# A change to a kernel

A Trainium2 kernel in raw Bass. Each change is traced through the code before it is run; then its result is given, and at the end why.

## The inputs

From the reference program:

~~~python
kernel_name = 'mk_cond_resid_d4_seqx_r8_8d15ba'
~~~

The reference program's inputs, by name, type and shape:

~~~text
x: float32 [128, 32, 128]
cond_1024: float32 [128, 128]
L0_cond_W_f: float32 [128, 128]
L0_cond_b_f: float32 [128]
L0_cond_W_i: float32 [128, 128]
L0_cond_b_i: float32 [128]
L0_cond_W_h: float32 [128, 128]
L0_cond_b_h: float32 [128]
L1_cond_W_router: float32 [8, 256]
L1_cond_router_bias: float32 [8]
L1_cond_s_w1: float32 [2, 256, 128]
L1_cond_s_w3: float32 [2, 256, 128]
L1_cond_s_w2: float32 [2, 128, 256]
L1_cond_r_w1: float32 [8, 128, 128]
L1_cond_r_w2: float32 [8, 128, 128]
L2_cond_weight: float32 [128, 128]
L3_cond_base_layer: float32 [128, 128]
L3_cond_w1: float32 [128, 128]
L3_cond_b1: float32 [128]
L3_cond_w2: float32 [128, 2048]
L3_cond_b2: float32 [2048]
L3_cond_ln_g: float32 [128]
L3_cond_ln_b: float32 [128]
~~~

## The kernel

This version passes the check below. Parts that the changes do not touch are left out, as marked.

~~~python
from contextlib import ExitStack
import concourse.bass as bass
from concourse import mybir
F32 = mybir.dt.float32
F32R = mybir.dt.float32r
BF16 = mybir.dt.bfloat16
ALU = mybir.AluOpType
ACT = mybir.ActivationFunctionType
AX_X = mybir.AxisListType.X
P = 128
B, S = 128, 32
N = B * S
NE, NS = 8, 4
# ... lines 14 to 18 left out
BANK = 512
T = 1024
NT = N // T
TB = T // S
PAD = S + 1
NK = NS + NE
NTT = N // P
GP = B // 16
V_BF, V_BI, V_BH, V_LNG, V_LNB, V_B1, V_B2 = 0, 1, 2, 3, 4, 5, 6
V_COLS = V_B2 + 2 * RANK
FIRST_USES = ["ae"]
# ... lines 30 to 37 stand in the diff
PAIRS = 3
assert len(FIRST_USES) % PAIRS == 0 and len(LOOP_USES) % PAIRS == 0
def place(uses, before):
    return {name: (i % PAIRS, before + i // PAIRS) for i, name in enumerate(uses)}
FIRST_BASE = NT
LOOP_BASE = FIRST_BASE + len(FIRST_USES) // PAIRS
# ... lines 44 to 51 stand in the diff
assert all((k in POOL_FIRST) == (k in POOL_LOOP) for k in range(NK - 3, NK))
ROUTES = ((0, T // P), (T // P, NTT))
def build(nc, xT, w0, w1, w2, w3, cond, condT, wr, vec, rbias, outT):
    with ExitStack() as ctx:
        def sb(name, shape, dt=F32):
            return ctx.enter_context(nc.sbuf_tensor(name, shape, dt))
        def sem(name):
            return ctx.enter_context(nc.semaphore(name))
        X = sb("X", [P, N])
# ... lines 61 to 66 left out
        m_hi = sb("m_hi", [P, T], F32R)
        m_lo = sb("m_lo", [P, T], F32R)
        n_hi = sb("n_hi", [P, T], F32R)
        n_lo = sb("n_lo", [P, T], F32R)
        h_hi = sb("h_hi", [P, 3, T], F32R)
        h_lo = sb("h_lo", [P, 3, T], F32R)
        w0_raw = sb("w0_raw", [P, 3 * P])
        w0_hi = sb("w0_hi", [P, 3 * P], F32R)
        w0_lo = sb("w0_lo", [P, 3 * P], F32R)
        W1C = (3 * NS + 2 * NE) * P
        w1_hi = sb("w1_hi", [P, W1C], F32R)
        w1_lo = sb("w1_lo", [P, W1C], F32R)
        w2_raw = sb("w2_raw", [P, 2 * P])
        w2_hi = sb("w2_hi", [P, 2 * P], F32R)
        w2_lo = sb("w2_lo", [P, 2 * P], F32R)
# ... lines 82 to 84 left out
        wr_sb = sb("wr_sb", [P, 2 * NE])
        vec_sb = sb("vec_sb", [P, V_COLS])
# ... lines 87 to 91 left out
        own = sb("own", [P, 16, S])
# ... lines 93 to 106 left out
        ysT = sb("ysT", [P, B])
        ysq = sb("ysq", [P, B])
        wsq = sb("wsq", [P, P])
        dT = sb("dT", [P, B])
        xab_hi = sb("xab_hi", [P, 4 * P], F32R)
        xab_lo = sb("xab_lo", [P, 4 * P], F32R)
        Lflat = L[:, :, :].rearrange("p b s -> p (b s)")
        w1_raw = Lflat[:, 0:W1C]
# ... lines 115 to 135 left out
        x2, x3, um = (Fb[:, i * T:(i + 1) * T] for i in range(1, 4))
        y, xm = (Gb[:, i * T:(i + 1) * T] for i in range(1, 3))
        assert B * RANK == T
        pair = [ctx.enter_context(nc.psum_tensor(f"pair{i}", [P, T], F32)) for i in range(PAIRS)]
        acc = ctx.enter_context(nc.psum_tensor("acc", [P, T], F32))
        d_ps = acc[:, T - B:T]
        cl_ps = acc[:, 0:NE]
# ... lines 143 to 149 stand in the diff
        x_rounded, x_split = sem("x_rounded"), sem("x_split")
        filled = [sem(f"pair_filled{i}") for i in range(PAIRS)]
        drained = [sem(f"pair_drained{i}") for i in range(PAIRS)]
        gate_sum = sem("gate_sum")
        log_sum, recip_sum = sem("log_sum"), sem("recip_sum")
        f_normed, info_ready, last_info = sem("f_normed"), sem("info_ready"), sem("last_info")
        scaled_later, x_initial = sem("scaled_later"), sem("x_initial")
        log_ret, log_cum, log_diff = sem("log_ret"), sem("log_cum"), sem("log_diff")
        scaling, exp_cum = sem("scaling"), sem("exp_cum")
        scaled_info, init_part = sem("scaled_info"), sem("init_part")
        hidden, x_first, x1_ready = sem("hidden"), sem("x_first"), sem("x1_ready")
        consts, ident_ready, zeros = sem("consts"), sem("ident_ready"), sem("zeros")
        const_step, tile_mask, fourth_ready = sem("const_step"), sem("tile_mask"), sem("fourth_ready")
        ln_stats, ln_var, ln_log, ln_rs, ln_out = (sem(f"ln{i}") for i in range(5))
        mod_in, d_full, d_log, d_ready = sem("mod_in"), sem("d_full"), sem("d_log"), sem("d_ready")
        cl_full, cl_spread = sem("cl_full"), sem("cl_spread")
        logits_full, logits_exp = sem("logits_full"), sem("logits_exp")
        route_step, gates_split = sem("route_step"), sem("gates_split")
        hid_hi, hid_lo_v, hid_lo_pool = sem("hid_hi"), sem("hid_lo_v"), sem("hid_lo_pool")
        chunk_done = sem("chunk_done")
        x2_ready, xm_ready, xm_hi, xm_lo = sem("x2_ready"), sem("xm_ready"), sem("xm_hi"), sem("xm_lo")
        mod_mul, x3_ready, x3_hi, x3_lo = sem("mod_mul"), sem("x3_ready"), sem("x3_hi"), sem("x3_lo")
        um_hi, um_lo = sem("um_hi"), sem("um_lo")
        x1_hi, x1_lo = sem("x1_hi"), sem("x1_lo")
        xab_rounded, xab_split = sem("xab_rounded"), sem("xab_split")
        y_free, y_out = sem("y_free"), sem("y_out")
        def cols(buf, j, n):
            return buf[:, bass.ds(j * n, n)] if not isinstance(j, int) else buf[:, j * n:(j + 1) * n]
        def by_batch(ap):
            return ap.rearrange("p (b s) -> p b s", s=S)
        def per_batch(tab, j, nb):
            return cols(tab, j, nb).unsqueeze(2).to_broadcast([P, nb, S])
        def at(j):
            return FIRST if isinstance(j, int) and j == 0 else LOOP
        def turn(uses, j, name):
            s, n = uses[name]
            return s, (n + 1 + j * LOOP_TURNS if uses is LOOP else n + 1)
        def wait_filled(eng, uses, j, name):
            s, n = turn(uses, j, name)
            eng.wait_ge(filled[s], n)
            return pair[s], drained[s]
        def wait_drained(eng, uses, j, name):
            s, n = turn(uses, j, name)
            eng.wait_ge(drained[s], n)
        def take_pair(pe, uses, j, name):
            s, n = turn(uses, j, name)
            pe.wait_ge(drained[s], n - 1)
            return pair[s], filled[s]
        def on_pool(j, k):
            return k in (POOL_FIRST if isinstance(j, int) and j == 0 else POOL_LOOP)
        def wait_hidden_low(eng, j, k):
            pool_makes = on_pool(j, k)
            def made(chunks):
                return sum(1 for c in chunks if (c in POOL_FIRST) == pool_makes)
            if isinstance(j, int) and j == 0:
                n = made(range(k + 1))
            else:
                per = sum(1 for c in range(NK) if (c in POOL_LOOP) == pool_makes)
                own_tile = sum(1 for c in range(k + 1) if (c in POOL_LOOP) == pool_makes)
                n = j * per + (made(range(NK)) - per + own_tile)
            eng.wait_ge(hid_lo_pool if pool_makes else hid_lo_v, n)
        def split_hidden(eng, engine, j, k):
            n = j * NK + k
            eng.wait_ge(hid_hi, n + 1)
            if not (isinstance(n, int) and n < 3):
                eng.wait_ge(chunk_done, n - 2)
            engine.tensor_tensor(h_lo[:, k % 3, :], act[k % 3], h_hi[:, k % 3, :].bitcast(F32),
                                 ALU.subtract).then_inc(hid_lo_pool if on_pool(j, k) else hid_lo_v, 1)
        block = ctx.enter_context(nc.Block())
# ... lines 219 to 232 stand in the diff
                wait_drained(sp, uses, at_j, "last")
                sp.dma_start(cols(outT, j, T), y).then_inc(y_out, 16)
                sp.wait_ge(y_out, 16 * j + 16)
                sp.sem_inc(y_free, 1)
            with sp.Fori(1, NT) as j:
                store(LOOP, j, j - 1)
            store(LAST, 0, NT - 1)
            sp.wait_ge(y_out, 16 * NT)
        @block.gpsimd
        def _(pool):
            pool.dma_start(rb_sb[:, :], rbias.partition_broadcast(P)).then_inc(rbias_in, 16)
            nc.gpsimd.memset(ident[:, :], 0.0).then_inc(const_step, 1)
            nc.gpsimd.memset(scan_L[:, :, :], 1.0).then_inc(const_step, 1)
            nc.gpsimd.memset(scan_H[:, :, :], 1.0).then_inc(const_step, 1)
            nc.gpsimd.memset(of_tile[:, :], 1.0).then_inc(tile_mask, 1)
# ... lines 248 to 253 left out
            nc.gpsimd.memset(own[:, :, :], 1.0).then_inc(const_step, 1)
# ... lines 255 to 257 left out
            for e in range(NE):
                last = nc.gpsimd.memset(rank_e[:, e:e + 1], float(NE - e))
            last.then_inc(const_step, 1)
# ... lines 261 to 265 left out
            nc.gpsimd.affine_select(out=own[:, :, :], in_=own[:, :, :], compare_op=ALU.is_ge, fill=0.0,
                                    base=0, pattern=[[-RANK, 16], [0, S]], channel_multiplier=1).then_inc(const_step, 1)
            pool.wait_ge(const_step, 9)
            nc.gpsimd.affine_select(out=own[:, :, :], in_=own[:, :, :], compare_op=ALU.is_ge, fill=0.0,
                                    base=RANK - 1, pattern=[[RANK, 16], [0, S]],
                                    channel_multiplier=-1).then_inc(consts, 1)
            for q in range(3):
                nc.gpsimd.affine_select(out=sel[:, :, :], in_=sel[:, :, :], compare_op=ALU.not_equal, fill=1.0,
                                        base=-NE * q, pattern=[[-1, NE], [0, P]],
                                        channel_multiplier=1).then_inc(const_step, 1)
# ... lines 276 to 285 stand in the diff
                nc.gpsimd.tensor_tensor(cols(Fb, t, T), cols(Fb, t, T), cols(Gb, t, T),
                                        ALU.mult).then_inc(f_normed, 1)
            def new_info(t):
                pool.wait_ge(recip_sum, t + 1)
                nc.gpsimd.tensor_tensor(cols(Cb, t, T), cols(Cb, t, T), cols(Gb, t, T),
                                        ALU.mult).then_inc(last_info, 1)
            def weigh(t):
                pool.wait_ge(scaling, t + 1)
                nc.gpsimd.tensor_tensor(cols(Cb, t, T), cols(Cb, t, T), cols(Gb, t, T),
                                        ALU.mult).then_inc(scaled_later, 1)
            def add_initial(t):
                pool.wait_ge(init_part, t + 1)
                nc.gpsimd.tensor_tensor(cols(X, t, T), cols(X, t, T), cols(Fb, t, T), ALU.add).then_inc(x_initial, 1)
            def initial(t):
# ... lines 300 to 306 stand in the diff
            initial(0)
            normalise(3)
            new_info(3)
            for t in range(1, NT):
# ... lines 311 to 318 left out
            with pool.Fori(1, NT) as j:
                for k in POOL_LOOP:
                    split_hidden(pool, nc.gpsimd, j, k)
        @block.scalar
        def _(a):
            a.dma_start(cols(X, 0, T), cols(xT, 0, T)).then_inc(x_in[0], 16)
# ... lines 325 to 331 stand in the diff
                                     bias=vec_sb[:, V_BF:V_BF + 1]).then_inc(drained[0], 1)
                a.wait_ge(filled[1], j + 1)
                nc.scalar.activation(cols(Gb, j, T), pair[1][:, :], ACT.Sigmoid,
                                     bias=vec_sb[:, V_BI:V_BI + 1]).then_inc(drained[1], 1)
            slots = [xs_hi, n_hi]
            def round_x(t):
                a.wait_ge(x_in[t], 16)
                if t >= 2:
                    a.wait_ge(filled[2], t - 1)
                nc.scalar.copy(slots[t % 2][:, :], cols(X, t, T)).then_inc(x_rounded, 1)
            round_x(0)
            for t in range(NT):
# ... lines 344 to 352 stand in the diff
            a.wait_ge(const_step, 8)
            a.preload_act_table_set("natural_log_exp_and_others")
            def reciprocal(t):
                a.wait_ge(gate_sum, t + 1)
# ... lines 357 to 375 left out
            nc.scalar.activation(dT[:, :], d_ps, ACT.Ln, bias=eps_c[:, 0:1]).then_inc(d_log, 1)
# ... lines 377 to 379 left out
            nc.scalar.activation(dT[:, :], dT[:, :], ACT.Exp, scale=-0.5).then_inc(d_ready, 1)
# ... lines 381 to 387 left out
            nc.scalar.copy(xs_hi[:, :], cols(X, 0, T)).then_inc(x1_hi, 1)
# ... lines 389 to 394 left out
            def activate(j, k):
# ... lines 396 to 398 left out
                elif not isinstance(j, int):
                    wait_hidden_low(a, j - 1, k - 3 + NK)
                nc.scalar.activation(act[k % 3], ps[:, :], ACT.Silu if k < NS else ACT.Gelu).then_inc(read, 1)
            def round_hidden(n, k, uses, j):
                wait_drained(a, uses, j, f"g{k}")
                if not (isinstance(n, int) and n < 3):
                    a.wait_ge(chunk_done, n - 2)
                nc.scalar.copy(h_hi[:, k % 3, :], act[k % 3]).then_inc(hid_hi, 1)
            def round_input(j):
                wait_filled(a, LOOP, j - 1, f"z{NK - 1}")
                a.wait_ge(x1_ready, NT)
                nc.scalar.copy(xs_hi[:, :], cols(X, j, T)).then_inc(x1_hi, 1)
            def round_mod(j):
                a.wait_ge(xm_ready, j + 1)
                nc.scalar.copy(m_hi[:, :], xm).then_inc(xm_hi, 1)
            def round_x3(j):
# ... lines 415 to 424 stand in the diff
                wait_drained(a, uses, j, "rank")
                nc.scalar.copy(m_hi[:, :], um).then_inc(um_hi, 1)
            def copy_gates(i):
                ps, read = wait_filled(a, FIRST, 0, f"gates_{i}")
                nc.scalar.copy(cols(gT, i, T), ps[:, :].bitcast(BF16)[0:3 * NE, 0:T]).then_inc(read, 1)
            for k in range(NK):
# ... lines 431 to 433 left out
                if k == 3:
                    ps, read = wait_filled(a, FIRST, 0, "h")
                    nc.scalar.activation(hT[:, :], ps[:, 0:B], ACT.Gelu,
                                         bias=vec_sb[:, V_B1:V_B1 + 1]).then_inc(read, 1)
                    copy_gates(0)
                if k in (4, 5, 6):
                    ps, read = wait_filled(a, FIRST, 0, f"logits_{k - 3}")
                    e = logits_1.rearrange("p (t n) -> p t n", t=NT - 1)[:, k - 4, :]
                    nc.scalar.copy(e, ps[:, 0:T // P * NE]).then_inc(read, 1)
                if k == 6:
                    for t in range(1, NT):
                        wait_drained(a, FIRST, 0, f"logits_{t}")
# ... lines 446 to 455 stand in the diff
                    if k == MOD_AT - 1:
                        round_mod(j - 1)
                    if k == MOD_AT + 1:
# ... lines 459 to 466 stand in the diff
            round_um(LAST, 0)
        @block.vector
        def _(v):
            v.wait_ge(w0_rounded, 1)
# ... lines 471 to 477 stand in the diff
                v.wait_ge(mod_in, 1)
                nc.vector.tensor_tensor(ysq[:, :], ysT[:, :], ysT[:, :], ALU.mult).then_inc(mod_in, 1)
                v.wait_ge(cond_in, 16)
                nc.vector.bn_stats(st6[:, :], cond_sb[:, :]).then_inc(ln_stats, 1)
                v.wait_ge(ln_stats, 1)
                nc.vector.bn_aggr(mv[:, :], st6[:, :]).then_inc(ln_var, 1)
            def gates(j):
                v.wait_ge(filled[2], j + 1)
                v.wait_ge(drained[1], j + 1)
                nc.vector.scalar_tensor_tensor(out=cols(Cb, j, T), in0=pair[2][:, :],
                                               scalar=vec_sb[:, V_BH:V_BH + 1], in1=cols(Gb, j, T),
                                               op0=ALU.add, op1=ALU.mult).then_inc(drained[2], 1)
                nc.vector.scalar_tensor_tensor(out=cols(Gb, j, T), in0=cols(Fb, j, T), scalar=EPS,
                                               in1=cols(Gb, j, T), op0=ALU.add, op1=ALU.add).then_inc(gate_sum, 1)
            slots = [(xs_hi, xs_lo), (n_hi, n_lo)]
            def split_x(t):
                hi, lo = slots[t % 2]
                v.wait_ge(x_rounded, t + 1)
                if t >= 2:
                    v.wait_ge(filled[2], t - 1)
                nc.vector.tensor_tensor(lo[:, :], cols(X, t, T), hi[:, :].bitcast(F32),
                                        ALU.subtract).then_inc(x_split, 1)
            split_x(0)
# ... lines 501 to 509 stand in the diff
            v.wait_ge(ident_ready, 1)
            nc.vector.tensor_reduce(fourth[:, :], ident[:, :].rearrange("p (t q) -> p q t", q=BT), AX_X,
                                    ALU.add).then_inc(fourth_ready, 1)
            v.wait_ge(fourth_ready, 1)
            nc.vector.tensor_copy(quarter[:, :, :],
                                  fourth[:, :].unsqueeze(2).to_broadcast([P, BT, S])).then_inc(cl_spread, 1)
            v.wait_ge(tile_mask, 3)
            v.wait_ge(cl_full, 1)
            nc.vector.tensor_tensor(cl_sb[:, :, :], cl_ps.unsqueeze(1).to_broadcast([P, NTT, NE]),
                                    of_tile[:, :].unsqueeze(2).to_broadcast([P, NTT, NE]),
                                    ALU.mult).then_inc(cl_spread, 1)
            def new_info(t):
                v.wait_ge(recip_sum, t + 1)
                nc.vector.tensor_tensor(cols(Cb, t, T), cols(Cb, t, T), cols(Gb, t, T),
                                        ALU.mult).then_inc(info_ready, 1)
            def cumulate(t):
                flat = Lflat[:, t * TB * PAD:(t + 1) * TB * PAD]
                v.wait_ge(log_ret, t + 1)
                nc.vector.tensor_tensor_scan(flat, scan_L[:, :, :].rearrange("p b s -> p (b s)"), flat, 0.0,
                                             ALU.mult, ALU.add).then_inc(log_cum, 1)
# ... lines 530 to 535 left out
                nc.vector.tensor_tensor(by_batch(cols(Gb, t, T)),
                                        L[:, t * TB:(t + 1) * TB, S:PAD].to_broadcast([P, TB, S]),
                                        L[:, t * TB:(t + 1) * TB, 0:S], ALU.subtract).then_inc(log_diff, 1)
            def weigh(t):
                v.wait_ge(scaling, t + 1)
                nc.vector.tensor_tensor(cols(Cb, t, T), cols(Cb, t, T), cols(Gb, t, T),
                                        ALU.mult).then_inc(scaled_info, 1)
            def accumulate(t):
# ... lines 544 to 547 left out
                nc.vector.tensor_tensor_scan(cols(Gb, t, T), scan_H[:, :, :].rearrange("p b s -> p (b s)"),
                                             cols(Cb, t, T), 0.0, ALU.mult, ALU.add).then_inc(hidden, 1)
# ... lines 550 to 631 left out
            def second_residual(j):
                v.wait_ge(chunk_done, j * NK + NK)
                nc.vector.scalar_tensor_tensor(out=x2, in0=acc[:, :], scalar=0.25, in1=cols(X, j, T),
                                               op0=ALU.mult, op1=ALU.add).then_inc(x2_ready, 1)
                v.wait_ge(x2_ready, j + 1)
                nc.vector.tensor_tensor(by_batch(xm), by_batch(x2), per_batch(ysT, j, TB),
                                        ALU.mult).then_inc(xm_ready, 1)
            def split_mod(j):
                v.wait_ge(xm_hi, j + 1)
                nc.vector.tensor_tensor(m_lo[:, :], xm, m_hi[:, :].bitcast(F32), ALU.subtract).then_inc(xm_lo, 1)
            def third_residual(uses, at_j, j):
                ps, read = wait_filled(v, uses, at_j, "mod")
                nc.vector.tensor_tensor(by_batch(x3), by_batch(ps[:, :]), per_batch(dT, j, TB),
                                        ALU.mult).then_inc(read, 1)
                wait_drained(v, uses, at_j, "mod")
                nc.vector.tensor_tensor(x3, x3, x2, ALU.add).then_inc(x3_ready, 1)
            def split_x3(j):
                v.wait_ge(x3_hi, j + 1)
                nc.vector.tensor_tensor(n_lo[:, :], x3, n_hi[:, :].bitcast(F32), ALU.subtract).then_inc(x3_lo, 1)
# ... lines 651 to 656 left out
            def mask_rank(uses, at_j):
                ps, read = wait_filled(v, uses, at_j, "rank")
                nc.vector.tensor_tensor(um.rearrange("p (g n) -> p g n", g=2),
                                        ps[:, :].rearrange("p (g n) -> p g n", g=2),
                                        own[:, :, :].rearrange("p b s -> p (b s)").unsqueeze(1)
                                        .to_broadcast([P, 2, BANK]), ALU.mult).then_inc(read, 1)
            def split_um(j):
                v.wait_ge(um_hi, j + 1)
                nc.vector.tensor_tensor(m_lo[:, :], um, m_hi[:, :].bitcast(F32), ALU.subtract).then_inc(um_lo, 1)
            def last_residual(uses, at_j, j):
                ps, read = wait_filled(v, uses, at_j, "last")
                v.wait_ge(y_free, j + 1)
                nc.vector.tensor_tensor(y, ps[:, :], x3, ALU.add).then_inc(read, 1)
            def generated(name, dst, col):
                ps, read = wait_filled(v, FIRST, 0, name)
                nc.vector.tensor_tensor(dst.rearrange("p (b r) -> p r b", r=RANK),
                                        ps[:, :].rearrange("p (r b) -> p r b", r=RANK),
                                        vec_sb[:, col:col + RANK].unsqueeze(2).to_broadcast([P, RANK, B]),
                                        ALU.add).then_inc(read, 1)
            v.wait_ge(rbias_in, 16)
# ... lines 677 to 680 left out
            for k in range(NK):
# ... lines 682 to 696 left out
                if k == 8:
                    generated("xb", XB, V_B2 + RANK)
                    route_gates(routes[1])
                if k == 9:
# ... lines 701 to 707 stand in the diff
                split_input(j)
                for k in range(NK):
                    multiply(j, k)
                    if k == 0:
                        split_hidden(v, nc.vector, j - 1, NK - 1)
# ... lines 713 to 718 left out
                    if k == MOD_AT:
                        third_residual(LOOP, j, j - 1)
                    if k == RANK_AT - 1:
                        split_x3(j - 1)
                        split_layers(j - 1)
                    if k == RANK_AT:
                        mask_rank(LOOP, j)
                    if k == LAST_AT - 1:
                        split_um(j - 1)
                    if k == LAST_AT:
                        last_residual(LOOP, j, j - 1)
            split_hidden(v, nc.vector, NT - 1, NK - 1)
            second_residual(NT - 1)
            split_mod(NT - 1)
            third_residual(LAST, 0, NT - 1)
            split_x3(NT - 1)
            split_layers(NT - 1)
            mask_rank(LAST, 0)
            split_um(NT - 1)
            last_residual(LAST, 0, NT - 1)
        @block.tensor
        def _(pe):
            def product(ps, w_hi, w_lo, x_hi, x_lo, first=True, last=True, before_lo=None, before_last=None):
                for w, x in ((w_hi, x_hi), (w_lo, x_hi), (w_hi, x_lo)):
                    if x is x_lo and before_lo is not None:
                        before_lo()
                    for h in range(2):
                        if x is x_lo and h == 1 and before_last is not None:
                            before_last()
                        c = slice(h * BANK, (h + 1) * BANK)
                        mm = nc.tensor.matmul(ps[:, c], w, x[:, c], start=first and w is w_hi and x is x_hi,
                                              stop=last and x is x_lo)
                return mm
            pe.wait_ge(w0_rounded, 1)
# ... lines 753 to 764 stand in the diff
            pe.wait_ge(ln_out, 1)
            pe.wait_ge(ident_ready, 1)
            ps, full = take_pair(pe, FIRST, 0, "ae")
            nc.tensor.transpose(ps[:, 0:P], xn[:, :], ident[:, :]).then_inc(full, 1)
# ... lines 769 to 781 left out
            def w1_of(i):
                return w1_hi[:, i * P:(i + 1) * P], w1_lo[:, i * P:(i + 1) * P]
            def fill(j, k):
# ... lines 785 to 794 left out
                product(ps, hi, lo, xs_hi, xs_lo, before_lo=split_done, before_last=second_free).then_inc(full, 1)
                s, _ = turn(at(j), j, f"g{k}")
                ps, full = pair[s], filled[s]
                if k < NS:
                    take_pair(pe, at(j), j, f"g{k}")
                    hi, lo = w1_of(NS + k)
                    product(ps, hi, lo, xs_hi, xs_lo).then_inc(full, 1)
                else:
                    if isinstance(j, int) and k == NS:
                        wait_drained(pe, FIRST, 0, "gates_0")
# ... lines 805 to 813 left out
            def collect(j, k):
                n = j * NK + k
                hi, lo = w1_of(2 * NS + k if k < NS else 3 * NS + NE + k - NS)
                pe.wait_ge(hid_hi, n + 1)
                mm = product(acc, hi, lo, h_hi[:, k % 3, :], h_lo[:, k % 3, :], first=(k == 0), last=(k == NK - 1),
                             before_lo=lambda: wait_hidden_low(pe, j, k))
                mm.then_inc(chunk_done, 1)
# ... lines 821 to 835 left out
            def modulated(uses, at_j, j):
                ps, full = take_pair(pe, uses, at_j, "mod")
                pe.wait_ge(xm_hi, j + 1)
                product(ps, w2_hi[:, 0:P], w2_lo[:, 0:P], m_hi, m_lo,
                        before_lo=lambda: pe.wait_ge(xm_lo, j + 1)).then_inc(full, 1)
            def rank_products(uses, at_j, j):
                ps, full = take_pair(pe, uses, at_j, "rank")
                pe.wait_ge(xab_split, 2 * j + 2)
                pe.wait_ge(x3_hi, j + 1)
                for w, x in ((xab_hi, n_hi), (xab_lo, n_hi), (xab_hi, n_lo)):
                    if x is n_lo:
                        pe.wait_ge(x3_lo, j + 1)
                    for g in range(2):
                        c = slice(g * BANK, (g + 1) * BANK)
                        mm = nc.tensor.matmul(ps[:, c], w[:, g * P:(g + 1) * P], x[:, c],
                                              start=(w is xab_hi and x is n_hi), stop=x is n_lo)
                mm.then_inc(full, 1)
            def last_products(uses, at_j, j):
                ps, full = take_pair(pe, uses, at_j, "last")
                product(ps, w2_hi[:, P:2 * P], w2_lo[:, P:2 * P], n_hi, n_lo, last=False)
                pe.wait_ge(um_hi, j + 1)
                for w, x in ((xab_hi, m_hi), (xab_lo, m_hi), (xab_hi, m_lo)):
                    if x is m_lo:
                        pe.wait_ge(um_lo, j + 1)
                    for g in range(2):
                        c = slice(g * BANK, (g + 1) * BANK)
# ... lines 862 to 868 stand in the diff
                if k == 0:
                    pe.wait_ge(logits_exp, 1)
                if k >= 2:
                    collect(0, k - 2)
                if k == 3:
                    wait_drained(pe, FIRST, 0, "ae")
                    pe.wait_ge(w3_in, 16)
                    ps, full = take_pair(pe, FIRST, 0, "h")
# ... lines 877 to 880 left out
                if k in (4, 5, 6):
                    ps, full = take_pair(pe, FIRST, 0, f"logits_{k - 3}")
                    route(k - 3, ps[:, 0:T // P * NE]).then_inc(full, 1)
                if k == 7:
                    wait_drained(pe, FIRST, 0, "h")
# ... lines 886 to 888 left out
                if k == 9:
                    ps, full = take_pair(pe, FIRST, 0, "xbT")
                    wait_drained(pe, FIRST, 0, "xb")
                    for g in range(GP):
                        mm = nc.tensor.transpose(ps[:, g * P:(g + 1) * P], XB[:, g * P:(g + 1) * P], ident[:, :])
                    mm.then_inc(full, 1)
                if k == 10:
# ... lines 896 to 901 stand in the diff
                    fill(j, k)
                    if k == 2:
                        pe.wait_ge(x2_ready, j)
                    if k < 2:
                        collect(j - 1, k - 2 + NK)
                    else:
                        collect(j, k - 2)
                    if k == MOD_AT:
                        modulated(LOOP, j, j - 1)
                    if k == RANK_AT:
                        rank_products(LOOP, j, j - 1)
                    if k == LAST_AT:
                        last_products(LOOP, j, j - 1)
            collect(NT - 1, NK - 2)
            collect(NT - 1, NK - 1)
            modulated(LAST, 0, NT - 1)
            rank_products(LAST, 0, NT - 1)
            last_products(LAST, 0, NT - 1)
def kernel(x, cond_1024, L0_cond_W_f, L0_cond_b_f, L0_cond_W_i, L0_cond_b_i, L0_cond_W_h, L0_cond_b_h,
           L1_cond_W_router, L1_cond_router_bias, L1_cond_s_w1, L1_cond_s_w3, L1_cond_s_w2, L1_cond_r_w1,
           L1_cond_r_w2, L2_cond_weight, L3_cond_base_layer, L3_cond_w1, L3_cond_b1, L3_cond_w2, L3_cond_b2,
           L3_cond_ln_g, L3_cond_ln_b):
    import numpy as np
    import concourse.bacc as bacc
    from concourse.bass_utils import run_bass_kernel_spmd
# ... lines 927 to 952 left out
    out = nc.dram_tensor("outT", (P, N), F32, kind="ExternalOutput").ap()
# ... lines 954 to 956 left out
~~~

## The check

Each version is built for the chip and then run in the instruction-level simulator with its race detector on. The run must end, and the outputs must be finite and agree with the reference within bounds. A version can fail by a data race, a semaphore race, a deadlock, NaN or inf, wrong values, a read of memory that it has not written, or a refusal by the build. The simulator fills memory that was never written with NaN and refuses most reads of bytes that still belong to an earlier tile.

## Change 1, to the kernel above

~~~diff
--- before.py
+++ after.py
@@ -30,8 +30,8 @@
 for _k in range(NK):
     FIRST_USES += [f"z{_k}", f"g{_k}"] + {3: ["h", "gates_0"], 4: ["logits_1"], 5: ["logits_2"],
                                           6: ["logits_3"], 7: ["xa"], 8: ["xb"], 9: ["xbT"],
-                                          10: ["gates_1", "gates_2", "gates_3"]}.get(_k, [])
-MOD_AT, RANK_AT, LAST_AT = 3, 6, 9
+                                          10: ["gates_1", "gates_2"], 11: ["gates_3"]}.get(_k, [])
+MOD_AT, RANK_AT, LAST_AT = 3, 6, 11
 LOOP_USES = [u for k in range(NK) for u in [f"z{k}", f"g{k}"] + {MOD_AT: ["mod"], RANK_AT: ["rank"],
                                                                  LAST_AT: ["last"]}.get(k, [])]
 LAST_USES = ["mod", "rank", "last"]
@@ -44,8 +44,7 @@
 LOOP_TURNS = len(LOOP_USES) // PAIRS
 FIRST = place(FIRST_USES, FIRST_BASE)
 LOOP = place(LOOP_USES, LOOP_BASE - LOOP_TURNS)
-assert all(FIRST[f"{w}{NK - 1}"][0] == LOOP[f"{w}{NK - 1}"][0] and LOOP[f"{w}{NK - 1}"][1] + 1 == LOOP_BASE
-           for w in "zg")
+assert all(FIRST[f"{w}{NK - 1}"] == LOOP[f"{w}{NK - 1}"] for w in "zg")
 LAST = place(LAST_USES, LOOP_BASE + LOOP_TURNS * (NT - 1))
 POOL_FIRST = (1, 2, 3, 4, 5, 6, 7, 8, 9)
 POOL_LOOP = (1, 3, 5, 7, 9)
@@ -143,7 +142,7 @@
         logits_0 = acc[:, BANK:BANK + T // P * NE]
         w0_in, w1_in, w2_in, w3_in = sem("w0_in"), sem("w1_in"), sem("w2_in"), sem("w3_in")
         x_in = [sem(f"x_in{t}") for t in range(NT)]
-        cond_in, small_in, rbias_in = sem("cond_in"), sem("small_in"), sem("rbias_in")
+        cond_in, vec_in, small_in, rbias_in = sem("cond_in"), sem("vec_in"), sem("small_in"), sem("rbias_in")
         w0_rounded, w0_split = sem("w0_rounded"), sem("w0_split")
         w1_rounded, w1_split = sem("w1_rounded"), sem("w1_split")
         w2_rounded, w2_split = sem("w2_rounded"), sem("w2_split")
@@ -219,14 +218,15 @@
         @block.sync
         def _(sp):
             sp.dma_start(w0_raw[:, :], w0).then_inc(w0_in, 16)
-            sp.dma_start(vec_sb[:, :], vec).then_inc(small_in, 16)
-            for t in range(1, NT):
-                sp.dma_start(cols(X, t, T), cols(xT, t, T)).then_inc(x_in[t], 16)
+            sp.dma_start(vec_sb[:, :], vec).then_inc(vec_in, 16)
+            sp.dma_start(cols(X, 1, T), cols(xT, 1, T)).then_inc(x_in[1], 16)
+            sp.dma_start(cols(X, 2, T), cols(xT, 2, T)).then_inc(x_in[2], 16)
+            sp.dma_start(w1_raw, w1).then_inc(w1_in, 16)
+            sp.dma_start(cols(X, 3, T), cols(xT, 3, T)).then_inc(x_in[3], 16)
             sp.dma_start(condT_sb[:, :], condT).then_inc(small_in, 16)
             sp.dma_start(wr_sb[:, :], wr).then_inc(small_in, 16)
             sp.dma_start(cond_sb[:, :], cond).then_inc(cond_in, 16)
             sp.dma_start(w2_raw[:, :], w2).then_inc(w2_in, 16)
-            sp.dma_start(w1_raw, w1).then_inc(w1_in, 16)
             sp.dma_start(w3_sb[:, :], w3).then_inc(w3_in, 16)
             sp.sem_inc(y_free, 1)
             def store(uses, at_j, j):
@@ -276,10 +276,12 @@
                 pool.wait_ge(const_step, 10 + q)
             pool.wait_ge(ident_ready, 1)
             nc.gpsimd.tensor_copy(identb[:, :], ident[:, :]).then_inc(consts, 1)
-            pool.wait_ge(w1_rounded, 1)
-            nc.gpsimd.tensor_tensor(w1_lo[:, :], w1_raw, w1_hi[:, :].bitcast(F32),
-                                    ALU.subtract).then_inc(w1_split, 1)
-            pool.wait_ge(w1_split, 1)
+            for h in range(2):
+                c = slice(h * W1C // 2, (h + 1) * W1C // 2)
+                pool.wait_ge(w1_rounded, h + 1)
+                nc.gpsimd.tensor_tensor(w1_lo[:, c], w1_raw[:, c], w1_hi[:, c].bitcast(F32),
+                                        ALU.subtract).then_inc(w1_split, 1)
+            pool.wait_ge(w1_split, 2)
             nc.gpsimd.memset(L[:, :, 0:1], 0.0).then_inc(zeros, 1)
             def normalise(t):
                 pool.wait_ge(recip_sum, t + 1)
@@ -300,7 +302,7 @@
                 pool.wait_ge(exp_cum, t + 1)
                 nc.gpsimd.tensor_tensor(by_batch(cols(Fb, t, T)), by_batch(cols(Fb, t, T)),
                                         per_batch(condT_sb, t, TB), ALU.mult).then_inc(init_part, 1)
-            pool.wait_ge(small_in, 16 * 3)
+            pool.wait_ge(small_in, 16 * 2)
             normalise(0)
             normalise(1)
             normalise(2)
@@ -325,7 +327,7 @@
             a.preload_act_table_set("sigmoid_and_others")
             a.wait_ge(w0_in, 16)
             nc.scalar.copy(w0_hi[:, :], w0_raw[:, :]).then_inc(w0_rounded, 1)
-            a.wait_ge(small_in, 16 * 3)
+            a.wait_ge(vec_in, 16)
             def gates(j):
                 a.wait_ge(filled[0], j + 1)
                 nc.scalar.activation(cols(Fb, j, T), pair[0][:, :], ACT.Sigmoid,
@@ -344,9 +346,10 @@
                 if t + 1 < NT:
                     round_x(t + 1)
                 gates(t)
-                if t == 1:
+                if t >= 1 and t < 3:
+                    c = slice((t - 1) * W1C // 2, t * W1C // 2)
                     a.wait_ge(w1_in, 16)
-                    nc.scalar.copy(w1_hi[:, :], w1_raw).then_inc(w1_rounded, 1)
+                    nc.scalar.copy(w1_hi[:, c], w1_raw[:, c]).then_inc(w1_rounded, 1)
             a.wait_ge(w2_in, 16)
             nc.scalar.copy(w2_hi[:, :], w2_raw[:, :]).then_inc(w2_rounded, 1)
             a.wait_ge(consts, 4)
@@ -415,10 +418,7 @@
                 a.wait_ge(x3_ready, j + 1)
                 nc.scalar.copy(n_hi[:, :], x3).then_inc(x3_hi, 1)
             def round_layers(j):
-                if isinstance(j, int) and j == 0:
-                    wait_drained(a, FIRST, 0, "xbT")
-                else:
-                    wait_filled(a, LOOP, j, "last")
+                wait_filled(a, LOOP, j, "last")
                 nc.scalar.copy(xab_hi[:, 0:2 * P], cols(XA, j, 2 * P)).then_inc(xab_rounded, 1)
                 nc.scalar.copy(xab_hi[:, 2 * P:4 * P], cols(XBT, j, 2 * P)).then_inc(xab_rounded, 1)
             def round_um(uses, j):
@@ -446,10 +446,12 @@
                     nc.scalar.activation(logits_1, logits_1, ACT.Exp, scale=-1.0).then_inc(logits_exp, 1)
                 if k == 10:
                     copy_gates(1)
+                if k == 11:
                     copy_gates(2)
-            round_layers(0)
+            wait_drained(a, FIRST, 0, "xbT")
             with a.Fori(1, NT) as j:
                 round_input(j)
+                a.preload_act_table_set("silu_and_others")
                 for k in range(NK):
                     activate(j, k)
                     round_hidden(j * NK + k - 1, (k - 1) % NK, LOOP, j - 1 if k == 0 else j)
@@ -459,8 +461,10 @@
                         round_x3(j - 1)
                     if k == RANK_AT + 1:
                         round_um(LOOP, j)
-                    if k == 11:
-                        round_layers(j)
+                    if k == 1:
+                        round_layers(j - 1)
+                    if k == NS - 1:
+                        a.preload_act_table_set("gelu_and_others")
             round_hidden(NT * NK - 1, NK - 1, LOOP, NT - 1)
             round_mod(NT - 1)
             round_x3(NT - 1)
@@ -471,7 +475,7 @@
             nc.vector.tensor_tensor(w0_lo[:, :], w0_raw[:, :], w0_hi[:, :].bitcast(F32),
                                     ALU.subtract).then_inc(w0_split, 1)
             def modulation():
-                v.wait_ge(small_in, 16 * 3)
+                v.wait_ge(small_in, 16 * 2)
                 v.wait_ge(w2_in, 16)
                 nc.vector.tensor_scalar(ysT[:, :], condT_sb[:, :], float(P) ** -0.5, None, ALU.mult).then_inc(mod_in, 1)
                 nc.vector.tensor_tensor(wsq[:, :], w2_raw[:, 0:P], w2_raw[:, 0:P], ALU.mult).then_inc(mod_in, 1)
@@ -501,9 +505,8 @@
             for t in range(NT):
                 if t + 1 < NT:
                     split_x(t + 1)
-                if t == 0:
-                    modulation()
                 gates(t)
+            modulation()
             v.wait_ge(w2_rounded, 1)
             nc.vector.tensor_tensor(w2_lo[:, :], w2_raw[:, :], w2_hi[:, :].bitcast(F32),
                                     ALU.subtract).then_inc(w2_split, 1)
@@ -701,7 +704,7 @@
                     ps, read = wait_filled(v, FIRST, 0, "xbT")
                     nc.vector.tensor_copy(XBT, ps[:, :]).then_inc(read, 1)
                     split_gates(routes[1])
-                if k == 10:
+                if k == 11:
                     ps, read = wait_filled(v, FIRST, 0, "gates_3")
                     nc.vector.tensor_copy(cols(gT, 3, T), ps[:, :].bitcast(BF16)[0:3 * NE, 0:T]).then_inc(read, 1)
             with v.Fori(1, NT) as j:
@@ -753,12 +756,13 @@
             pe.wait_ge(w0_split, 1)
             slots = [(xs_hi, xs_lo), (n_hi, n_lo)]
             for t in range(NT):
-                pe.wait_ge(x_split, t + 1)
+                pe.wait_ge(x_rounded, t + 1)
                 for m in range(3):
                     if t >= 1:
                         pe.wait_ge(drained[m], t)
                     w = slice(m * P, (m + 1) * P)
-                    product(pair[m], w0_hi[:, w], w0_lo[:, w], *slots[t % 2]).then_inc(filled[m], 1)
+                    product(pair[m], w0_hi[:, w], w0_lo[:, w], *slots[t % 2],
+                            before_lo=lambda: pe.wait_ge(x_split, t + 1)).then_inc(filled[m], 1)
             nc.tensor.matmul(cl_ps, condT_sb[:, :], wr_sb[:, NE:2 * NE], start=True, stop=True).then_inc(cl_full, 1)
             pe.wait_ge(mod_in, 3)
             nc.tensor.matmul(d_ps, wsq[:, :], ysq[:, :], start=True, stop=True).then_inc(d_full, 1)
@@ -862,7 +866,7 @@
                         mm = nc.tensor.matmul(ps[:, c], w[:, (2 + g) * P:(3 + g) * P], x[:, c],
                                               start=False, stop=x is m_lo)
                 mm.then_inc(full, 1)
-            pe.wait_ge(w1_split, 1)
+            pe.wait_ge(w1_split, 2)
             pe.wait_ge(w2_split, 1)
             for k in range(NK):
                 fill(0, k)
@@ -896,6 +900,7 @@
                     pe.wait_ge(gates_split, 2)
                     transpose_gates(1)
                     transpose_gates(2)
+                if k == 11:
                     transpose_gates(3)
             with pe.Fori(1, NT) as j:
                 for k in range(NK):
~~~

### Trace

1. Hunks in order.
   - `FIRST_USES`: `gates_3` moves to k = 11. `LAST_AT` goes from 9 to 11.
   - The layout assert becomes full equality of slot and count.
   - New semaphore `vec_in`.
   - Sync queue: `vec` now raises `vec_in`; `w1` is issued between x tiles 2 and 3; `condT` and `wr` are the only loads left on `small_in`.
   - Pool: `w1_lo` is made in two halves, with `w1_split` counting to 2; the `small_in` target becomes 32.
   - Scalar: waits `vec_in` instead of `small_in` 48; `w1_hi` is rounded in halves at t = 1, 2; `round_layers` loses its j = 0 branch; `copy_gates(2)` moves to k = 11; `round_layers(0)` is replaced by a wait on `xbT`; inside the loop, table preloads are added and `round_layers(j - 1)` runs at k = 1 instead of `round_layers(j)` at k = 11.
   - Vector: the `small_in` target becomes 32; `modulation()` moves after all four gates; the `gates_3` copy moves to k = 11.
   - Tensor: waits `x_rounded` first and `x_split` before the low part; `w1_split` 2; `transpose_gates(3)` moves to k = 11.

2. Does the new assert hold? NK = 12 and FIRST has 36 uses: ae is 0, z10/g10 are 29/30, gates_1/gates_2 are 31/32, z11/g11 are 33/34, gates_3 is 35. With base 4, z11 = (0, 15) and g11 = (1, 15). LOOP has 27 uses, so 9 turns; LOOP_BASE = 16 and the place base is 7. There z11 is index 24 = (0, 15) and g11 is 25 = (1, 15). They are equal, and `last` is 26 = (2, 15). The build passes these asserts.

3. Do the pair turns line up across the seam? LOOP z0 at j = 1 is slot 0, needing `drained[0]` of 7 + 9 = 16. The last FIRST use of slot 0 is z11, turn 16. On slot 2, gates_3 ends at 16 and g0 is index 1 on slot 1, also after 16. Counts agree.

4. Halves of w1: W1C = (12 + 16)·128 = 3584, so the slices are 0:1792 and 1792:3584. Scalar writes half 0 at t = 1 and half 1 at t = 2, each after `w1_in` 16. Pool waits `w1_rounded` h + 1 for each half. PE waits `w1_split` 2, and `memset(L[:, :, 0:1])` follows `w1_split` 2. The scalar writes into L stand in lines left out, so their waits cannot be checked. Nothing printed breaks here.

5. PE on x: the first two passes use only hi, guarded by `x_rounded` t + 1. The low pass calls `before_lo`, which waits `x_split` t + 1. The lambda runs during the same t, so late binding does no harm. Slot reuse is still held by `filled[2]` ≥ t − 1. That part is ordered.

6. Removed wait: scalar's `a.wait_ge(small_in, 16 * 3)` ordered more than scalar's own read of `vec_sb`. Scalar's reads are served by `vec_in`. Vector's `vec_sb` read of V_BH in `gates` follows `drained[1]`, raised by scalar after `vec_in`. Who else relied on it?

   PE runs `nc.tensor.matmul(cl_ps, condT_sb[:, :], wr_sb[:, NE:2 * NE], ...)` right after its t loop, before `pe.wait_ge(mod_in, 3)`. Formerly PE's waits on `drained[0]` ≥ 1 implied that scalar had passed `small_in` 48, so both loads had landed.

7. Does any wait still order that matmul after the DMAs into `condT_sb` and `wr_sb`? PE's waits up to that point are:
   - `w0_rounded`, `w0_split`: these depend on `w0_in` only.
   - `x_rounded` up to 4: depends on `x_in[0..3]`.
   - `x_split` up to 4: vector subtracts after `x_rounded`.
   - `drained[0..2]` up to 3: scalar's sigmoids after `vec_in`, and vector's gates after `filled` and `drained[1]`.

   None includes `small_in`. Vector's `modulation()`, which does wait `small_in` 32, now stands after `gates(3)`; `gates(3)` needs `filled[2]` 4, and vector's later increments are not waited on before the matmul. Pool's `small_in` wait is never passed to PE before it either.

   The sync queue issues x tile 3 before `condT` and `wr`. Even a completed `x_in[3]` says nothing of later DMAs, and the Trainium skill's DMA page says completion is not FIFO per issuing engine. The matmul's reads are therefore unordered with the two DMA writes. They may well have landed by then in time, but nothing makes it so.

8. The other side of moving modulation: `d_ps` matmul waits `mod_in` 3, and vector raises it after `small_in` 32 and `w2_in`, so `ysq` and `wsq` are safe. That wait comes one line too late for `cl_ps`.

9. Layers: the scalar Fori runs j = 1, 2, 3 and now calls `round_layers(j - 1)`, for layers 0, 1, 2. At j = 1 it waits LOOP turn 0 of `last`, `filled[2]` ≥ 16, which is gates_3. At j = 2 it waits 25, which is `last` of trip 1, the last reader of layer 0's `xab_hi`. Reuse is sound.

10. What makes layer 3? The old trip j = 3 called `round_layers(3)`. In the new tail the lines are `round_hidden(...)`, `round_mod(NT - 1)`, `round_x3(NT - 1)`, and then `round_um(LAST, 0)`. No call for NT − 1 stands there, and line numbering leaves no unseen line in between (old 459 to 466 fill the hunk, 467 is `round_um`). `xab_rounded` stops at 6.

    PE's `rank_products(LAST, 0, NT - 1)` waits `xab_split` ≥ 8. `split_layers` stands in left-out lines; it most likely waits on `xab_rounded` above 6, in which case vector never proceeds and the run hangs at its tail. Without such a wait it would use stale layer 2 data.

11. Remaining places: `split_um(j - 1)` at k = 10 and `last_residual` at k = 11 match PE's `last_products` at k = 11. `m_hi` written by `round_um` at k = 7 is consumed before the next trip's `round_mod` at k = 2, since that waits on `xm_ready` after vector's `last_residual`. Table preloads touch no tensor.

12. Weighing: two faults stand. The missing layer 3 rounding points to a hang at the very end of the run. The unordered read of `condT_sb` and `wr_sb` by the `cl_ps` matmul occurs in the opening phase, and it exists on every schedule for a detector that follows semaphore order. It is met first, so a data race is the forecast, with the tail hang as the next likeliest report.

Verdict before the run: it fails with a data race (chance of passing: 3 in 100).

### Result

The version failed with a data race.

~~~text
RaceCondition: Single-core race (core 0)
READ(wr_sb) without proper synchronization with prior op WRITE(wr_sb) that updates small_in to 32, but this READ only waited on small_in >= 0. The prior op is SDMA packets on HWDGE queue of SP (qSPDynamicHW) engines 0,1,2,3,4,5,6,7,8,9,10,11,12,13,14,15 (#7 on engine 0).
Prior Instruction I-59 :  SP DMACopy out=[dt.float32@wr_sb_set:[[16, 128], [1, 16]]] in=[dt.float32@wr_set:[[16, 128], [1, 16]]] queue=qSPDynamicHW mode=Copy oob_is_err=True cce_op=AluOpType.bypass single_packet=False ant_dge_precooked=True  update:S[small_in]+=16
Current Instruction I-1215 :  PE Matmult out=[dt.float32@acc_set:[[1024, 128], [1, 8]]] in=[dt.float32@wr_sb_set+8:[[16, 128], [1, 8]], dt.float32@condT_sb_set:[[128, 128], [1, 128]]] start_tensor_calc=True stop_tensor_calc=True tile_size=(128, 128) tile_position=(0, 0)  update:S[cl_full]++1
~~~

## Trying a fix

Step 7 found it: I-59 raises `small_in` to 32 for `wr_sb`, while PE matmul I-1215 waited only for 0. A direct PE wait for 32 covers `wr_sb` and `condT_sb`. Step 10's lost layer is mended too: the scalar tail regains `round_layers(NT - 1)`.

~~~diff
--- before.py
+++ after.py
@@ -467,4 +467,5 @@
                         a.preload_act_table_set("gelu_and_others")
             round_hidden(NT * NK - 1, NK - 1, LOOP, NT - 1)
+            round_layers(NT - 1)
             round_mod(NT - 1)
             round_x3(NT - 1)
@@ -764,4 +765,5 @@
                     product(pair[m], w0_hi[:, w], w0_lo[:, w], *slots[t % 2],
                             before_lo=lambda: pe.wait_ge(x_split, t + 1)).then_inc(filled[m], 1)
+            pe.wait_ge(small_in, 16 * 2)
             nc.tensor.matmul(cl_ps, condT_sb[:, :], wr_sb[:, NE:2 * NE], start=True, stop=True).then_inc(cl_full, 1)
             pe.wait_ge(mod_in, 3)
~~~

Both loads on `small_in` must finish before PE passes 32, and neither waits for PE. In the tail, `round_layers(3)` waits `filled[2]` of 16 + 27 = 43, the `last` of trip 3, so layer 2's readers are done; PE reaches it without the tail's rounding. `xab_rounded` then ends at 8. The main risk is a left-out line, such as a scalar write into `L` still tied to the first half of `w1_split`. A pass is likely. Chance of passing: 83 in 100.

The patched version passed the check.

The run confirms that the two added lines pass together; neither ran alone, so `round_layers(NT - 1)` is not proven separately, and nothing ran on a chip. The patch cures the fault, keeping the change's parts. It gives up only `cl_ps` starting before both loads land; `mod_in` 3 already requires them one line later. "Regains" is false of the tail: the call stood in the loop at k = 11.

## Why change 1 failed

The rule is in the Trainium skill's DMA page: only a DMA's full completion count shows that its data landed. So a chain of waits back to that count makes a reader on any engine safe, and PE's matmul had none.

Before the change, scalar's wait for `small_in` 48 stood ahead of its x rounding, so the `x_split` and `drained` counts that PE awaited implied all three loads; vector's `modulation()` at t = 0 waited for the same count. The change took both away from the path to PE.

A chip has the same unordered read, so it could use stale bytes of `wr_sb` or `condT_sb`; how often was not measured.

The trace in hindsight. The forecast of a data race was right. Steps 6 and 7 decided it: the removed scalar wait, the list of PE's waits, and `modulation()` now after `gates(3)`. Recounted: 36 uses in FIRST; z11 and g11 at (0, 15) and (1, 15) in both tables; LOOP z0 at j = 1 needs 16; `xab_split` target 8 against `xab_rounded` 6.

The result settles the `wr_sb` race; the message shows `condT_sb` only as the matmul's other operand, though it had the same gap. Step 10's missing layer 3 was never seen to fail, because the race came first. Its hang rested on left-out `split_layers`, a guess; the patched version has the call and passes, which agrees with step 10 but does not show which failure the missing call would have given. Step 4's waits for the writes into L also stood in left-out lines; the patched version's pass found no fault there.

To carry over. When a wait on a load's semaphore is removed, narrowed or moved later on one engine, list every engine that reads the loaded buffers and check that each still has a wait chain to the load's full count before its first read.
